# A change to a kernel

A Trainium2 kernel in Tile for eight cores. Each change is traced through the code before it is run; then its result is given, and at the end why.

## The inputs

From the reference program:

~~~python
kernel_name = 'mk_conv_seq_d1_conv_nchw256_8f67ee'
_drawn_inputs = setup_float32
def setup_float32(seed: int = 0):
    np.random.seed(seed)
    _w = jnp.asarray
    def _rec_inputs():
        import jax
        import jax.numpy as jnp
        _gk = jax.random.key(0)
        x = 7.22e-05 + 1 * jax.random.normal(jax.random.fold_in(_gk, 1), (32, 256, 32, 32), jnp.float32)
        return x
    x = _rec_inputs()
    def _L0_conv_setup():
        import jax, jax.numpy as jnp
        import numpy as np
        GROUPS = 8
        EPS = 1e-05
        def _group_norm(x, w, b):
            B, C, H, W = x.shape
            xr = x.reshape(B, GROUPS, C // GROUPS, H, W)
            mean = xr.mean(axis=(2, 3, 4), keepdims=True)
            var = xr.var(axis=(2, 3, 4), keepdims=True)
            h = (xr - mean) * jax.lax.rsqrt(var + EPS)
            h = h.reshape(B, C, H, W)
            return h * w[None, :, None, None] + b[None, :, None, None]
        key = jax.random.key(0)
        ks = jax.random.split(key, 4)
        B, C, H, W = (32, 256, 32, 32)
        x = jax.random.normal(ks[0], (B, C, H, W), dtype=jnp.float32)
        norm_w = jnp.ones((C,), dtype=jnp.float32)
        norm_b = jnp.zeros((C,), dtype=jnp.float32)
        qkv_w = jax.random.normal(ks[1], (3 * C, C), dtype=jnp.float32) * (1.0 / np.sqrt(C))
        qkv_b = jnp.zeros((3 * C,), dtype=jnp.float32)
        proj_w = jax.random.normal(ks[2], (C, C), dtype=jnp.float32) * (1.0 / np.sqrt(C))
        proj_b = jnp.zeros((C,), dtype=jnp.float32)
        return {'x': x, 'norm_w': norm_w, 'norm_b': norm_b, 'qkv_w': qkv_w, 'qkv_b': qkv_b, 'proj_w': proj_w, 'proj_b': proj_b}
    _L0_conv_all = _L0_conv_setup()
    _L0_conv_in = {k: v for k, v in _L0_conv_all.items() if k in ('norm_w', 'norm_b', 'qkv_w', 'qkv_b', 'proj_w', 'proj_b', )}
    del _L0_conv_all
    return {
        "x": x,
        "L0_conv_norm_w": _L0_conv_in["norm_w"],
        "L0_conv_norm_b": _L0_conv_in["norm_b"],
        "L0_conv_qkv_w": _L0_conv_in["qkv_w"],
        "L0_conv_qkv_b": _L0_conv_in["qkv_b"],
        "L0_conv_proj_w": _L0_conv_in["proj_w"],
        "L0_conv_proj_b": _L0_conv_in["proj_b"],
    }
def setup_float32(seed=0):
    import zlib
    import numpy as np
    out = dict(_drawn_inputs(seed))
    spreads = {'L0_conv_norm_w': (1.0, 0.2),
     'L0_conv_norm_b': (0.0, 0.1),
     'L0_conv_qkv_b': (0.0, 0.1),
     'L0_conv_proj_b': (0.0, 0.1)}
    factors = {}
    for name, (base, spread) in spreads.items():
        noise = np.random.default_rng([zlib.crc32(name.encode()), seed]).standard_normal(out[name].shape)
        drawn = base * np.exp(spread * noise) if base else spread * noise
        out[name] = jnp.asarray(drawn.astype(out[name].dtype))
    for name, factor in factors.items():
        out[name] = (out[name] * factor).astype(out[name].dtype)
    return out
def setup_inputs():
    return {k: jnp.asarray(v).astype(jnp.bfloat16) for k, v in setup_float32(0).items()}
~~~

## The kernel

This version passes the check below.

~~~python
import itertools
from concourse import mybir
from concourse import bass
from concourse.libnrt import PhysicalAddress, get_dma_mask_from_physical, logical_to_physical_core_id
from concourse.masks import make_identity
BF = mybir.dt.bfloat16
F32 = mybir.dt.float32
ALU = mybir.AluOpType
ACTF = mybir.ActivationFunctionType
ENG = mybir.EngineType
NB = 4
BLOCKS = [(b, q, 512) for b in range(NB - 1) for q in (0, 512)][:-1]
BLOCKS += [(NB - 2, q, 256) for q in (512, 768)]
BLOCKS += [(NB - 1, q, 256) for q in range(0, 1024, 256)]
NCH = len(BLOCKS)
WHOLE = 4
OWN_SEM = NCH - 2
CHUNKS = [c for n in range(NCH) for c in ([(n, (0, 1))] if n < WHOLE else [(n, (0,)), (n, (1,))])]
LN_SAFE = 40.0
def input_shard_spec():
    return {}
def target_of(arm):
    rank = arm.logical % 8
    pa = PhysicalAddress.from_phys(
        logical_to_physical_core_id(arm.logical - rank, arm.node_id_4), node_id=arm.node_id_4
    )
    return rank, pa
def kernel(tc, ins, outs):
    nc = tc.nc
    x = ins["x"].rearrange("b c h w -> b c (h w)")
    out = outs[0].rearrange("b c h w -> b c (h w)")
    with (
        tc.sbuf_pool(name="big", bufs=1) as big,
        tc.sbuf_pool(name="work", bufs=2) as work,
        tc.psum_pool(name="ps", bufs=2) as ps,
        tc.manual_schedule(engines={ENG.PE, ENG.Activation, ENG.DVE, ENG.Pool, ENG.SP}),
    ):
        land = [big.tile([128, 7, 2, nq] if n < WHOLE else [128, 2, 7, nq], BF, name=f"land{n}") for n, (_, _, nq) in enumerate(BLOCKS[:-1])]
        nq = BLOCKS[-1][2]
        tail0 = big.tile([128, 7, nq], BF, name="tail0")
        tail1 = big.tile([128, 7, nq + NCH], BF, name="tail1")
        final = big.tile([128, 2 * nq + NCH], BF, name="final")
        flags = tail1[:, :, nq:]
        mine = final[:, 2 * nq:]
        xt = [big.tile([128, 2, 1024], BF, name=f"xt{b}") for b in range(NB)]
        wqkv = big.tile([128, 6, 256], BF, name="wqkv")
        wp = big.tile([128, 2, 256], BF, name="wp")
        vrow = big.tile([14, 128], BF, name="vrow")
        nc.scalar.preload_act_table_set("natural_log_exp_and_others")
        for arm in tc.SwitchCoreId([ENG.SP, ENG.Activation], n=128):
            src = x[arm.logical % 8 * NB].rearrange("(h p) n -> p h n", p=128)
            nc.sync.dma_start(out=xt[0][:, 0:1], in_=src[:, 0:1])
            for i in range(2):
                nc.scalar.dma_start(out=xt[0][:, 1:2, i * 512:(i + 1) * 512], in_=src[:, 1:2, i * 512:(i + 1) * 512])
        def load_vec(eng, r0, name):
            src = ins[name].rearrange("(t p) -> t p", p=128)
            eng.dma_start(out=vrow[r0:r0 + src.shape[0], :], in_=src)
        w_src = ins["L0_conv_qkv_w"].rearrange("(t p) c -> p t c", p=128)
        load_vec(nc.sync, 0, "L0_conv_norm_w")
        nc.sync.dma_start(out=wqkv[:, 0:4], in_=w_src[:, 0:4])
        nc.sync.dma_start(out=wqkv[:, 4:6], in_=w_src[:, 4:6])
        nc.sync.dma_start(out=wp[:], in_=ins["L0_conv_proj_w"].rearrange("(t p) c -> p t c", p=128))
        warm = big.tile([128, 256], BF, name="warm")
        nc.vector.memset(warm[:], 0.0)
        ident = big.tile([128, 128], BF, name="ident")
        make_identity(nc, ident[:])
        load_vec(nc.gpsimd, 2, "L0_conv_norm_b")
        load_vec(nc.gpsimd, 4, "L0_conv_qkv_b")
        load_vec(nc.gpsimd, 10, "L0_conv_proj_b")
        G = big.tile([128, 128], F32, name="G")
        nc.vector.memset(G[:], 0.0)
        for g in range(4):
            eng = nc.vector if g < 2 else nc.gpsimd
            eng.memset(G[32 * g:32 * g + 32, 32 * g:32 * g + 32], 1.0 / 32)
        ones = big.tile([128, 128], BF, name="ones")
        nc.gpsimd.memset(ones[:], 1.0)
        spare = work.tile([128, 8, 512], BF, name="P", tag="P")
        junk = spare[:, 0:2, :].rearrange("p a n -> p (a n)")
        nc.gpsimd.memset(flags, 0.0)
        def mm_tile(dt=F32, n=512):
            return ps.tile([128, n], dt, name="mm", tag="mm", bufs=4)
        def sp_tile(dt=F32, n=2 * 512):
            return ps.tile([128, n], dt, name="sp", tag="sp", bufs=2)
        wps = sp_tile(F32, 512)
        def warm_up(k):
            for _ in range(2 * k):
                nc.tensor.matmul(wps[:, 0:256], lhsT=warm[:, 0:128], rhs=warm[:, 0:256], start=True, stop=True)
        warm_up(9)
        M32 = big.tile([128, 2, 256], F32, name="M32")
        Mbf = big.tile([128, 2, 256], BF, name="Mbf")
        W32 = big.tile([128, 2, 256], F32, name="W32")
        Wbf = big.tile([128, 2, 256], BF, name="Wbf")
        wpT = big.tile([128, 2, 256], BF, name="wpT")
        vec = big.tile([128, 12], F32, name="vec")
        vecb = big.tile([128, 12], BF, name="vecb")
        cst = big.tile([128, 4], F32, name="cst")
        vt = [big.tile([128, 8, 256], BF, name=f"vt{i}") for i in range(2)]
        state = [dict() for _ in range(NB)]
        late = []
        def flush():
            todo = sorted(late, key=lambda t: t[0])
            late.clear()
            for _, f in todo:
                f()
        def moments(bs):
            mv = work.tile([128, 2, len(bs), 2], F32, name="mv", tag=f"mv{len(bs)}", bufs=1)
            for i, b in enumerate(bs):
                state[b].update(mv=mv[:, :, i, :], all=mv)
        def stats_dve(b, h):
            s = state[b]
            st = work.tile([128, 2, 6], F32, name="st", tag="st")
            for i in range(2):
                nc.vector.bn_stats(st[:, i, :], xt[b][:, h, i * 512:(i + 1) * 512])
            nc.vector.bn_aggr(s["mv"][:, :, h], st[:].rearrange("p a s -> p (a s)"))
            mean, square = s["mv"][:, 0, h:h + 1], s["mv"][:, 1, h:h + 1]
            nc.vector.scalar_tensor_tensor(square, mean, mean, square, op0=ALU.mult, op1=ALU.add)
        def stats_act(b, h):
            s = state[b]
            nc.scalar.activation(junk, xt[b][:, h, :], ACTF.Identity, scale=1.0 / 1024,
                                 accum_out=s["mv"][:, 0, h:h + 1])
            nc.scalar.activation(junk, xt[b][:, h, :], ACTF.Square, scale=1.0 / 32,
                                 accum_out=s["mv"][:, 1, h:h + 1])
        Gbf = big.tile([128, 128], BF, name="Gbf")
        def split(bs):
            m = 4 * len(bs)
            state[bs[0]]["terms"] = terms = work.tile([128, 3, m], BF, name="terms", tag=f"terms{m}", bufs=1)
            rest = state[bs[0]]["all"][:].rearrange("p s b h -> p (s b h)")
            for i in range(3):
                nc.gpsimd.tensor_copy(terms[:, i, :], rest)
                if i < 2:
                    left = work.tile([128, m], F32, name="left", tag=f"left{m}")
                    nc.gpsimd.tensor_tensor(left[:], rest, terms[:, i, :], op=ALU.subtract)
                    rest = left[:]
        def group(bs, first=None, meanwhile=None):
            m = 2 * len(bs)
            gps = mm_tile(F32, 2 * m)
            if len(bs) > 1:
                for i in range(3):
                    nc.tensor.matmul(gps[:], lhsT=Gbf[:], rhs=state[bs[0]]["terms"][:, i, :], start=(i == 0), stop=(i == 2))
            else:
                nc.tensor.matmul(gps[:], lhsT=G[:], rhs=state[bs[0]]["all"][:].rearrange("p s b h -> p (s b h)"),
                                 start=True, stop=True)
            if first:
                first()
            v2, r, a, gm = (work.tile([128, m], F32, name=k, tag=f"{k}{m}") for k in ("v2", "r", "a", "gm"))
            mb = work.tile([128, m], BF, name="mb", tag=f"mb{m}")
            nc.vector.tensor_copy(gm[:], gps[:, 0:m])
            nc.vector.tensor_mul(v2[:], gm[:], gm[:])
            nc.vector.scalar_tensor_tensor(v2[:], gps[:, m:2 * m], 1e-5, v2[:], op0=ALU.add, op1=ALU.subtract)
            nc.scalar.activation(v2[:], v2[:], ACTF.Ln)
            nc.scalar.activation(r[:], v2[:], ACTF.Exp, scale=-0.5)
            nc.gpsimd.tensor_copy(mb[:], gm[:])
            if meanwhile:
                meanwhile()
            for i, b in enumerate(bs):
                hs = slice(2 * i, 2 * i + 2)
                nc.gpsimd.tensor_tensor(a[:, hs], r[:, hs], vec[:, 0:2], op=ALU.mult)
                state[b].update(r=r[:, hs], a=a[:, hs], mb=mb[:, hs])
        def scale_one(b, key, src, urgent=False):
            s = state[b]
            s[key] = dst = work.tile([128, 2, 256], BF, name=key, tag=key)
            for h in range(2):
                if urgent:
                    nc.vector.tensor_scalar(dst[:, h, :], src[:, h, :], s["r"][:, h:h + 1], vec[:, h:h + 1],
                                            op0=ALU.mult, op1=ALU.mult)
                else:
                    eng = nc.vector if key == "Mb" else nc.gpsimd
                    eng.tensor_scalar_mul(dst[:, h, :], src[:, h, :], s["a"][:, h:h + 1])
        def offset(b, key, w, k):
            s = state[b]
            ups = mm_tile(F32, 2)
            for h in range(2):
                for c in range(2):
                    nc.tensor.matmul(ups[:, h:h + 1], lhsT=s[w][:, c, h * 128:(h + 1) * 128],
                                     rhs=s["mb"][:, c:c + 1], start=(c == 0), stop=(c == 1))
            s[key] = u = work.tile([128, 2], F32, name=key, tag=key, bufs=3)
            nc.vector.tensor_sub(u[:], cst[:, 2 * k:2 * k + 2], ups[:])
            if k == 0:
                nc.vector.tensor_mul(u[:], u[:], s["a"])
        def proj_t(b, q, h):
            s = state[b]
            if "t" not in s:
                s["t"] = work.tile([128, 2, 1024], BF, name="t", tag="t")
            p = mm_tile()
            for c in range(2):
                nc.tensor.matmul(p[:], lhsT=s["Mb"][:, c, h * 128:(h + 1) * 128],
                                 rhs=xt[b][:, c, q * 512:(q + 1) * 512], start=(c == 0), stop=(c == 1))
            return p
        def evac_t(b, q, h, p):
            s = state[b]
            dst = s["t"][:, h, q * 512:(q + 1) * 512]
            if h:
                nc.vector.tensor_scalar(dst, p[:], s["a"][:, h:h + 1], s["ut"][:, h:h + 1],
                                        op0=ALU.mult, op1=ALU.add)
            else:
                nc.scalar.activation(dst, p[:], ACTF.Identity, scale=s["a"][:, h:h + 1], bias=s["ut"][:, h:h + 1])
        def proj_v(b, j):
            s = state[b]
            p = mm_tile()
            for jj in range(2):
                for c in range(2):
                    nc.tensor.matmul(p[:, jj * 256:(jj + 1) * 256],
                                     lhsT=xt[b][:, c, (2 * j + jj) * 128:(2 * j + jj + 1) * 128],
                                     rhs=s["Wb"][:, c, :], start=(c == 0), stop=(c == 1))
            dst = vt[b % 2][:, 2 * j:2 * j + 2, :]
            copy = nc.vector.tensor_copy if j % 2 else nc.scalar.copy
            late.append((0, lambda: copy(dst, p[:].rearrange("p (j n) -> p j n", j=2))))
        blk = [dict() for _ in range(NCH)]
        def scores(n):
            b, q0, nq = BLOCKS[n]
            s = state[b]
            P = work.tile([128, 8, nq], BF, name="P", tag="P")
            A = work.tile([128, 2, nq], BF, name="A", tag="A")
            D = work.tile([128, nq], BF, name="D", tag="D")
            blk[n].update(P=P, D=D)
            def add(k):
                if k == 1:
                    nc.vector.tensor_add(A[:], P[:, 0:2, :], P[:, 2:4, :])
                else:
                    nc.vector.tensor_add(A[:], A[:], P[:, 2 * k:2 * k + 2, :])
            def fold():
                nc.vector.tensor_add(D[:], A[:, 0, :], A[:, 1, :])
            g = 1024 // nq
            for k in range(8 // g):
                sp = sp_tile()
                for jj in range(g):
                    j = g * k + jj
                    for c in range(2):
                        nc.tensor.matmul(sp[:, jj * nq:(jj + 1) * nq], lhsT=xt[b][:, c, j * 128:(j + 1) * 128],
                                         rhs=s["t"][:, c, q0:q0 + nq], start=(c == 0), stop=(c == 1))
                flush()
                nc.scalar.activation(P[:, g * k:g * k + g, :], sp[:].rearrange("p (j n) -> p j n", j=g),
                                     ACTF.Exp, scale=1.0 / 16)
                for m in range(g * k // 2, g * (k + 1) // 2):
                    if m and (n < NCH - 1 or m == 1):
                        late.append((1.2 if m == 3 else 1, lambda m=m: add(m)))
                        if m == (1 if n == NCH - 1 else 3):
                            late.append((1.4, fold))
                yield
        def attend(n, cc):
            b, q0, nq = BLOCKS[n]
            P, D = blk[n]["P"], blk[n]["D"]
            last = n == NCH - 1
            if last:
                og = [final[:, 0:nq], final[:, nq:2 * nq]]
            else:
                og = work.tile([128, 2, nq], BF, name="og" if n < OWN_SEM else f"og{n}", tag="og" if n < OWN_SEM else f"og{n}",
                               bufs=3 if n < OWN_SEM else 1)
                blk[n]["og"] = og
                og = [og[:, 0, :], og[:, 1, :]]
            rz = work.tile([128, 512], F32, name="rz", tag="rz")
            def invert(zb):
                ln = work.tile([128, 512], F32, name="ln", tag="ln")
                nc.scalar.activation(ln[:, 0:nq], zb[:, 0:nq], ACTF.Ln)
                nc.scalar.activation(rz[:, 0:nq], ln[:, 0:nq], ACTF.Exp, scale=-1.0)
                late.append((1 if last else 3, lambda: nc.vector.tensor_reduce(
                    mine[:, n:n + 1], ln[:, 0:nq], axis=mybir.AxisListType.X, op=ALU.max, apply_absolute_value=True)))
            if n >= OWN_SEM:
                first = 0 if last else 1
                xu = big.tile([128, 2 - first, nq], F32, name=f"xu{n}")
                for h in range(first, 2):
                    nc.gpsimd.tensor_scalar(xu[:, h - first, :], xt[b][:, h, q0:q0 + nq], state[b]["uo"][:, h:h + 1], None, op0=ALU.add)
            def finish(h, p):
                o = work.tile([128, 512], F32, name="o", tag="o")
                if last or (h and n >= OWN_SEM):
                    cuts = [slice(q, q + nq // 2) for q in (0, nq // 2)]
                    parts = p
                    for c, part in zip(cuts, parts):
                        nc.vector.tensor_mul(o[:, c], part, rz[:, c])
                    for c in cuts:
                        nc.vector.tensor_tensor(og[h][:, c], o[:, c], xu[:, h - first, c], op=ALU.add)
                    ship(n, (h,), cc)
                    return
                nc.vector.tensor_mul(o[:, 0:nq], p[:, 0:nq], rz[:, 0:nq])
                def complete():
                    nc.vector.scalar_tensor_tensor(og[h], o[:, 0:nq], state[b]["uo"][:, h:h + 1],
                                                   xt[b][:, h, q0:q0 + nq], op0=ALU.add, op1=ALU.add)
                    hs = next(hs for m, hs in CHUNKS if m == n and h in hs)
                    if h == hs[-1]:
                        ship(n, hs, cc)
                return complete
            def finish_between():
                done = []
                at = (1.3, 1.5) if n == NCH - 3 else (2, 2)
                late.append((at[0], lambda: done.append(finish(1, p))))
                late.append((at[1], lambda: done[0]()))
            def row_sums():
                zb = mm_tile()
                parts = [D[:], *(P[:, j, :] for j in range(4, 8))] if last else [D[:]]
                for i, part in enumerate(parts):
                    nc.tensor.matmul(zb[:, 0:nq], lhsT=ones[:], rhs=part, start=(i == 0), stop=(i == len(parts) - 1))
                late.append((0, lambda: invert(zb)))
            def by_halves(h):
                half = nq // 2
                ends = [mm_tile(F32, half) for _ in range(2)]
                for i, p in enumerate(ends):
                    for j in range(8):
                        nc.tensor.matmul(p[:], lhsT=vt[b % 2][:, j, h * 128:(h + 1) * 128],
                                         rhs=P[:, j, i * half:(i + 1) * half], start=(j == 0), stop=(j == 7))
                    if i:
                        late.append((2, lambda: finish(h, [p[:] for p in ends])))
                    yield
            if last:
                row_sums()
            for h in range(2):
                if last or (h and n >= OWN_SEM):
                    yield from by_halves(h)
                    continue
                p = mm_tile()
                for jq in range(2):
                    for j in range(4 * jq, 4 * jq + 4):
                        nc.tensor.matmul(p[:, 0:nq], lhsT=vt[b % 2][:, j, h * 128:(h + 1) * 128], rhs=P[:, j, :],
                                         start=(j == 0), stop=(j == 7))
                        if (n, h, j) == (NCH - 2, 0, 5):
                            row_sums()
                    if h == 0 and jq == 1:
                        if n < NCH - 2:
                            row_sums()
                        late.append((2, lambda p=p: (finish(0, p) or (lambda: None))()))
                    elif h == jq == 1:
                        finish_between()
                    yield
        owed = []
        def ship(n, hs, cc):
            b, q0, nq = BLOCKS[n]
            k = CHUNKS.index((n, hs))
            h0, h1 = hs[0], hs[-1] + 1
            last = n == NCH - 1
            if last:
                src, dst = ((final[:, 0:nq], tail0[:]), (final[:, nq:], tail1[:]))[h0]
                own, lands = final[:, 0:2 * nq].rearrange("p (h n) -> p h n", h=2), [dst[:, :, 0:nq]]
            else:
                og = blk[n]["og"]
                src, dst = (og[:], land[n][:]) if n < WHOLE else (og[:, h0, :], land[n][:, h0])
                own = og[:]
                lands = [land[n][:, :, h] if n < WHOLE else land[n][:, h] for h in hs]
            if h1 == 2:
                nc.sync.dma_start(out=out[b, :, q0:q0 + nq].rearrange("(h p) n -> p h n", p=128), in_=own)
            out_r = out.rearrange("(r b) (h p) n -> b h p r n", b=NB, p=128)
            def store(eng, r0, r1):
                for h, t in zip(hs, lands):
                    eng.dma_start(out=out_r[b, h, :, r0:r1, q0:q0 + nq], in_=t[:, r0 - 1:r1 - 1])
            split, end = n >= NCH - 2, (n, hs) == CHUNKS[-1]
            parts = [(1, 4, cc.sems[k]), (4, 8, cc.sems[k + 4])] if split else [(1, 8, cc.sems[k])]
            def expect(arm, r0, r1, sem):
                tot = 0
                for r in range(r0, r1):
                    peer = logical_to_physical_core_id(arm.logical + r, arm.node_id_4)
                    tot += get_dma_mask_from_physical(peer, arm.pa.phys).bit_count()
                cc.wait_inc(sem, tot, acquire=[dst[:, r0 - 1:r1 - 1]])
            if split and (last or h0):
                owed.append((nc.scalar, expect, store, *parts[0]))
            if last or not split:
                owed.append((nc.sync, expect, store, *parts[-1]))
            if last and not end:
                engines = [ENG.Pool]
            else:
                engines = [ENG.Pool, ENG.SP, ENG.Activation] if end else [ENG.Pool, ENG.SP]
            for arm in tc.SwitchCoreId(engines, n=128):
                rank, pa = target_of(arm)
                if rank:
                    mask = get_dma_mask_from_physical(arm.pa.phys, pa.phys)
                    done = cc.sems[len(CHUNKS) + 4 + (mask.bit_count() == 16)] if n >= OWN_SEM else None
                    sem = next(sem for r0, r1, sem in parts if r0 <= rank < r1)
                    cc.remote_dma(dst[:, rank - 1], src, remote_sem=sem, pid=pa.pnc, routing_id=pa.rid,
                                  dma_engine_mask=mask, local_sem=done)
                    if done is not None:
                        cc.wait_inc(done, mask.bit_count(), acquire_for_writing=[src], block_collective=end)
                else:
                    if n == 0:
                        cc.wait_entry_barrier(synchronizes=[*(t[:] for t in land), tail0[:], tail1[:]])
                    if split and not last:
                        for part in parts[h0:]:
                            expect(arm, *part)
                            store(nc.sync, *part[:2])
                    elif end or not last:
                        for eng, wait, put, r0, r1, sem in owed:
                            wait(arm, r0, r1, sem)
                            put(eng, r0, r1)
            if end or not split:
                owed.clear()
        def run(*streams):
            todo = [[0, k, g] for k, g in streams]
            first = todo[0]
            while todo:
                st = min(todo, key=lambda t: (t[0] + (0.1 if t is first else 0.5)) / t[1])
                st[0] += 1
                if next(st[2], "end") == "end" or st[0] == st[1]:
                    for _ in st[2]:
                        pass
                    todo.remove(st)
        with tc.collective(replica_groups=[list(range(8))], shared_outs=[*(t[:] for t in land), tail0[:], tail1[:]], sems=len(CHUNKS) + 6) as cc:
            moments([0])
            stats_act(0, 0)
            stats_dve(0, 1)
            for b in range(1, NB):
                nc.vector.memset(xt[b][:, 0:2, 0:1], 0.0)
            for arm in tc.SwitchCoreId([ENG.SP], n=128):
                for b in range(1, NB):
                    nc.sync.dma_start(out=xt[b][:], in_=x[arm.logical % 8 * NB + b].rearrange("(h p) n -> p h n", p=128))
            mps = [mm_tile(F32, 256), sp_tile(F32, 256)]
            def product(h, o):
                nc.tensor.matmul(mps[h][:], lhsT=wqkv[:, o, h * 128:(h + 1) * 128], rhs=wqkv[:, 2 + o, :],
                                 start=(o == 0), stop=(o == 1))
            tps = mm_tile(BF)
            product(1, 0)
            product(1, 1)
            vps = mm_tile(BF, 16)
            nc.tensor.transpose(vps[:, 0:12], vrow[0:12, :], ident[0:12, 0:12])
            nc.vector.tensor_copy(vec[:], vps[:, 0:12])
            nc.scalar.activation(W32[:, 1, :], mps[1][:], ACTF.Copy, scale=vec[:, 1:2])
            def other_half():
                product(0, 0)
                product(0, 1)
                for o in range(2):
                    for t in range(2):
                        nc.tensor.transpose(tps[:, o * 256 + t * 128:o * 256 + (t + 1) * 128],
                                            wp[:, t, o * 128:(o + 1) * 128], ident[:])
                nc.scalar.copy(M32[:, 0, :], mps[0][:])
            def cast():
                nc.vector.tensor_copy(wpT[:], tps[:].rearrange("p (h n) -> p h n", h=2))
                nc.gpsimd.tensor_copy(vecb[:], vec[:])
                nc.vector.tensor_copy(Mbf[:, 1, :], mps[1][:])
                nc.gpsimd.tensor_copy(Mbf[:, 0, :], M32[:, 0, :])
            group([0], other_half, cast)
            warm_up(3)
            gw = mm_tile()
            for h in range(2):
                for o in range(2):
                    nc.tensor.matmul(gw[:, h * 256:(h + 1) * 256], lhsT=wqkv[:, 4 + o, h * 128:(h + 1) * 128],
                                     rhs=wpT[:, o, :], start=(o == 0), stop=(o == 1))
            cps = mm_tile(F32, 2)
            for h in range(2):
                hs = slice(h * 128, (h + 1) * 128)
                for o in range(2):
                    nc.tensor.matmul(cps[:, h:h + 1], lhsT=wqkv[:, 2 + o, hs], rhs=vecb[:, 4 + o:5 + o],
                                     start=(o == 0), stop=False)
                for c in range(2):
                    nc.tensor.matmul(cps[:, h:h + 1], lhsT=Mbf[:, c, hs], rhs=vecb[:, 2 + c:3 + c],
                                     start=False, stop=(c == 1))
            s = state[0]
            s["Mb"] = work.tile([128, 2, 256], BF, name="Mb", tag="Mb")
            nc.vector.tensor_scalar(s["Mb"][:, 0, :], M32[:, 0, :], s["r"][:, 0:1], vec[:, 0:1], op0=ALU.mult, op1=ALU.mult)
            nc.scalar.activation(s["Mb"][:, 1, :], W32[:, 1, :], ACTF.Copy, scale=s["r"][:, 1:2])
            nc.vector.tensor_copy(cst[:, 0:2], cps[:])
            nc.scalar.copy(W32[:], gw[:].rearrange("p (h n) -> p h n", h=2))
            offset(0, "ut", "Mb", 0)
            p00 = proj_t(0, 0, 0)
            p01 = proj_t(0, 0, 1)
            evac_t(0, 0, 0, p00)
            nc.scalar.copy(M32[:, 1, :], mps[1][:])
            evac_t(0, 0, 1, p01)
            p10 = proj_t(0, 1, 0)
            p11 = proj_t(0, 1, 1)
            evac_t(0, 1, 0, p10)
            scale_one(0, "Wb", W32, True)
            evac_t(0, 1, 1, p11)
            nc.gpsimd.tensor_copy(Wbf[:], W32[:])
            nc.gpsimd.tensor_copy(Gbf[:], G[:])
            def const_v():
                cps = mm_tile(F32, 2)
                for h in range(2):
                    hs = slice(h * 128, (h + 1) * 128)
                    for o in range(2):
                        nc.tensor.matmul(cps[:, h:h + 1], lhsT=wpT[:, o, hs], rhs=vecb[:, 8 + o:9 + o],
                                         start=(o == 0), stop=False)
                    for c in range(2):
                        nc.tensor.matmul(cps[:, h:h + 1], lhsT=Wbf[:, c, hs], rhs=vecb[:, 2 + c:3 + c],
                                         start=False, stop=(c == 1))
                nc.vector.tensor_add(cst[:, 2:4], cps[:], vec[:, 10:12])
                offset(0, "uo", "Wb", 1)
                yield
            def stats(b, bs):
                if b == bs[0]:
                    moments(bs)
                for h in range(2):
                    stats_dve(b, h)
                    if h and b == bs[-1] and len(bs) > 1:
                        split(bs)
                    yield
            def pause():
                yield
            def groups(bs):
                group(bs)
                yield
            def scales(b):
                scale_one(b, "Mb", M32)
                scale_one(b, "Wb", W32)
                yield
            def make_t(b):
                for q in range(2):
                    for h in range(2):
                        if q + h == 0:
                            p = proj_t(b, 0, 0)
                            offset(b, "ut", "Mb", 0)
                        else:
                            p = proj_t(b, q, h)
                        late.append((0, lambda q=q, h=h, p=p: evac_t(b, q, h, p)))
                        yield
            def make_v(b):
                for j in range(4):
                    proj_v(b, j)
                    if b and j == 1:
                        offset(b, "uo", "Wb", 1)
                    yield
            def s_len(n):
                return 8 * BLOCKS[n][2] // 1024
            for n in range(NCH):
                b, q0, nq = BLOCKS[n]
                if n == 2:
                    flush()
                streams = [(s_len(n), scores(n))]
                if n:
                    streams.append((4, attend(n - 1, cc)))
                if n == 0:
                    streams.append((5, itertools.chain(make_v(0), const_v())))
                    streams.append((3, itertools.chain(pause(), stats(1, [1]))))
                elif n == 1:
                    streams.append((8, itertools.chain(pause(), groups([1]), pause(), scales(1), make_t(1))))
                    streams.append((2, stats(2, [2, 3])))
                elif q0 == 0:
                    if b < NB - 1:
                        streams.append((4, make_v(b)))
                    else:
                        streams.append((2, vs))
                    if n == 2:
                        streams.append((5, itertools.chain(stats(3, [2, 3]), pause(), pause(), groups([2, 3]))))
                    elif b + 1 < NB:
                        streams.append((1, scales(b + 1)))
                elif q0 >= 512 and b + 1 < NB:
                    if q0 == 512:
                        ts = make_t(b + 1)
                    if n == 3:
                        streams.append((6, itertools.chain(scales(2), pause(), ts)))
                        run(*streams)
                        continue
                    streams.append((nq // 128, itertools.islice(ts, nq // 128)))
                    if q0 > 512:
                        vs = make_v(b + 1)
                        streams.append((2, itertools.islice(vs, 2)))
                run(*streams)
            for _ in attend(NCH - 1, cc):
                flush()
            top = big.tile([128, 2], F32, name="top")
            safe = big.tile([128, 1], mybir.dt.int32, name="safe")
            nc.vector.tensor_reduce(top[:, 0:1], flags, axis=mybir.AxisListType.XY, op=ALU.max)
            nc.vector.tensor_reduce(top[:, 1:2], mine, axis=mybir.AxisListType.X, op=ALU.max)
            nc.vector.tensor_scalar(safe[:], top[:, 0:1], top[:, 1:2], LN_SAFE, op0=ALU.max, op1=ALU.is_le)
        def redo(b):
            xf = xt[0]
            nc.sync.dma_start(out=xf[:], in_=x[bass.ds(b, 1)].rearrange("o (h p) n -> p (o h) n", p=128))
            k = 0
            s = state[0] = dict()
            moments([k])
            for h in range(2):
                stats_dve(k, h)
            group([k])
            scale_one(k, "Mb", M32)
            scale_one(k, "Wb", W32)
            offset(k, "ut", "Mb", 0)
            offset(k, "uo", "Wb", 1)
            for q in range(2):
                for h in range(2):
                    evac_t(k, q, h, proj_t(k, q, h))
            for j in range(4):
                proj_v(k, j)
                flush()
            with tc.For_i(0, 1024, 128) as q0:
                qs = bass.ds(q0, 128)
                sp = sp_tile()
                for g in range(2):
                    for c in range(2):
                        nc.tensor.matmul(sp[:, g * 512:(g + 1) * 512], lhsT=s["t"][:, c, qs],
                                         rhs=xf[:, c, g * 512:(g + 1) * 512], start=(c == 0), stop=(c == 1))
                m = work.tile([128, 1], F32, name="m", tag="m")
                z = work.tile([128, 1], F32, name="z", tag="z")
                nc.vector.tensor_reduce(m[:], sp[:], axis=mybir.AxisListType.X, op=ALU.max)
                nc.vector.tensor_scalar_mul(m[:], m[:], -1.0 / 16)
                both = work.tile([128, 8, 512], BF, name="P", tag="P")
                P = both[:, 0:2, :].rearrange("p a n -> p (a n)")
                PT = both[:, 2:4, :].rearrange("p a n -> p (a n)")
                nc.scalar.activation(P, sp[:], ACTF.Exp, scale=1.0 / 16, bias=m[:], accum_out=z[:])
                nc.vector.reciprocal(z[:], z[:])
                nc.vector.tensor_scalar_mul(P, P, z[:])
                pp = sp_tile(BF, 1024)
                for j in range(8):
                    nc.tensor.transpose(pp[:, j * 128:(j + 1) * 128], P[:, j * 128:(j + 1) * 128], ident[:])
                nc.scalar.copy(PT, pp[:])
                og = work.tile([128, 2, 128], BF, name="og", tag="og", bufs=3)
                for h in range(2):
                    av = mm_tile()
                    for j in range(8):
                        nc.tensor.matmul(av[:, 0:128], lhsT=vt[k % 2][:, j, h * 128:(h + 1) * 128],
                                         rhs=PT[:, j * 128:(j + 1) * 128], start=(j == 0), stop=(j == 7))
                    nc.vector.scalar_tensor_tensor(og[:, h, :], av[:, 0:128], s["uo"][:, h:h + 1], xf[:, h, qs],
                                                   op0=ALU.add, op1=ALU.add)
                nc.sync.dma_start(out=out[bass.ds(b, 1), :, qs].rearrange("o (h p) n -> p (o h) n", p=128), in_=og[:])
        ok = nc.values_load(safe[0:1, 0:1], min_val=0, max_val=1)
        with tc.If(ok == 0, preferred_fallthrough_block=False):
            with tc.For_i(0, NB * 8, 1) as b:
                redo(b)
~~~

## The check

Each version is built for the chip and then run in the instruction-level simulator with its race detector on. The run must end, and the outputs must be finite and agree with the reference within bounds. A version can fail by a data race, a semaphore race, a deadlock, NaN or inf, wrong values, a read of memory that it has not written, or a refusal by the build. The simulator fills memory that was never written with NaN and refuses most reads of bytes that still belong to an earlier tile. Tile gives a tile its slot at its first write; tiles of one tag take their slots in the order in which the code first writes them, while other ready work may be reordered; a deadlock over slots is found when the kernel is built.

## Change 1, to the kernel above

~~~diff
--- before.py
+++ after.py
@@ -287,6 +287,11 @@
             def row_sums():
                 zb = mm_tile()
                 parts = [D[:], *(P[:, j, :] for j in range(4, 8))] if last else [D[:]]
+                if len(parts) == 1:
+                    w = nq // 2
+                    for i in range(2):
+                        nc.tensor.matmul(zb[64 * i:64 * i + 64, 0:w], lhsT=ones[:, 0:64], rhs=D[:, i * w:(i + 1) * w], start=True, stop=True)
+                    parts = []
                 for i, part in enumerate(parts):
                     nc.tensor.matmul(zb[:, 0:nq], lhsT=ones[:], rhs=part, start=(i == 0), stop=(i == len(parts) - 1))
                 late.append((0, lambda: invert(zb)))
~~~

### Trace

1. The diff has one hunk, inside `row_sums()` of `attend`. For every block but the last (`len(parts) == 1`), the single matmul `ones[:]` by `D[:]` into `zb[:, 0:nq]` gives way to two matmuls. They write `zb[0:64, 0:w]` and `zb[64:128, 0:w]` with `w = nq // 2`, `lhsT=ones[:, 0:64]`, and `rhs` the first or second half of `D`. Then `parts = []` makes the old loop empty. The PSUM tag is `mm` (4 bufs, one bank each). No semaphore or slot count changes.

2. Shapes. For n=0, nq=512 and w=256. `lhsT` is [128, 64], `rhs` is [128, 256], so the output is [64, 256]; `zb[0:64, 0:256]` and `zb[64:128, 0:256]` match. For n=5 (nq=256), w=128 and the outputs are [64, 128]. Operands start at partition 0 with K=128. The output start partitions are 0 and 64, both legal column-tile positions for M=64. Nothing here calls for a refusal.

3. Are the two start flags in one bank a hazard? The Trainium skill's PSUM page says `first_mm` clears bits over the bank times the quadrants that the matmul writes. Matmul i=0 covers quadrants 0 and 1; i=1 covers quadrants 2 and 3. Neither group accumulates further, so neither flag harms a sum. Both have the same row tile (K=128), and different column tiles may access one bank at once. That suspicion closes on the disjoint quadrants.

4. What does the new bank hold? Partitions 0..63 of columns 0..w-1 hold the sums of D over columns 0..w-1. Partitions 64..127 of the same columns hold the sums for queries w..2w-1. Columns w..nq-1 of `zb` receive no write in this version, on any partition.

5. Who reads it? `late.append((0, lambda: invert(zb)))` runs `nc.scalar.activation(ln[:, 0:nq], zb[:, 0:nq], ACTF.Ln)`. For n=0 this reads columns 0..511 on all 128 partitions, while only columns 0..255 were written. `invert` has no edit, and `rz[:, 0:nq]` is then used in `nc.vector.tensor_mul(o[:, 0:nq], p[:, 0:nq], rz[:, 0:nq])`. The layout was packed by the producer, but no consumer unpacks it.

6. Could the unwritten half be covered by something else? `zb = mm_tile()` asks for a fresh tile with shape [128, 512] F32, one bank of tag `mm`. The tag's slots have rotated through earlier tiles: `mps[0]`, `tps`, `vps`, `gps`, the projections and others. Columns 256..511 of that bank therefore hold bytes of an earlier tile such as a `proj_v` or `proj_t` output, or were never written. The stated check refuses most reads of bytes that still belong to an earlier tile, and fills memory never written with NaN. Between `mm_tile()` and `invert` the only writes to `zb` are the two new matmuls.

7. Is the read reached? In the run for n=1, `attend(0, cc)` is streamed. With h=0, jq=1 and n < NCH-2, `row_sums()` is called and `invert(zb)` is queued at priority 0. The next `flush()` from `scores(1)` emits it. The activation depends on the two matmuls only, and no later writer fills the other columns. So the first `invert`, block 0, already meets it on every core.

8. A middle and a late trip. n=5 has nq=256, w=128: columns 128..255 are read unwritten. n=NCH-2: BLOCKS has 5 entries of 512, then 2 and 4 of 256, so NCH=11; n=9 calls `row_sums()` after j=5 and has the same gap with nq=256. At n=10 `last` is true, `parts` has 5 entries and the old loop runs with `zb[:, 0:nq]` fully written; it is untouched.

9. Had stale bytes been accepted, the values would still be wrong. `rz[64:128, 0:w]` would scale query columns 0..w-1 by the sums of queries w..nq-1, and `Ln` of stale projections, often negative, would give NaN. Both lie downstream of the read in step 5.

10. Race check: PE writes `zb`, ACT reads it afterwards, with the dependency tracked on the tile and the overlap of columns 0..w-1. Slot release still follows the ACT read. `D` is read by PE twice rather than once, after `fold`. No ordering is lost, and slot order of tag `mm` is unchanged, so no deadlock arises.

11. Weighing: the packed sums occupy half of the columns, while `invert` reads all of `nq`. The unwritten half is met at the first `invert`, on any schedule, before NaN or wrong values can reach an output. The forecast is a refused read of bytes not written under this tile; NaN is the second possibility, and wrong values come third.

Verdict before the run: it reads memory that it has not written, or goes out of bounds (chance of passing: 2 in 100).

### Result

The version read memory that it had not written, or went out of bounds.

~~~text
concourse.bass_interp.WorkerFailure: Worker process crashed during simulation: 1 (exit code 1), 2 (exit code 1), 3 (exit code 1), 4 (exit code 1), 5 (exit code 1), 6 (exit code 1), 7 (exit code 1), 8 (exit code 1)
Worker 1 raised RuntimeError: Attempt to read data for psum tensor mm_1183 (id: 28) accessed memory that's potentially conflicting with
- mm_1063 (line 81, id: 15)
~~~

## Trying a fix

Step 5 found it: `invert` reads `zb[:, 0:nq]`, but only columns below `w` are written. `mm_1183` is a `zb`; `mm_1063` (line 81, id 15) is its slot's earlier tile. `Ln` must unpack both halves onto all partitions, so that `rz` and `mine`, later read at partition 0, cover every query.

~~~diff
--- before.py
+++ after.py
@@ -252,5 +252,11 @@
             def invert(zb):
                 ln = work.tile([128, 512], F32, name="ln", tag="ln")
-                nc.scalar.activation(ln[:, 0:nq], zb[:, 0:nq], ACTF.Ln)
+                if last:
+                    nc.scalar.activation(ln[:, 0:nq], zb[:, 0:nq], ACTF.Ln)
+                else:
+                    w = nq // 2
+                    for i in range(2):
+                        for j in range(2):
+                            nc.scalar.activation(ln[64 * j:64 * j + 64, i * w:(i + 1) * w], zb[64 * i:64 * i + 64, 0:w], ACTF.Ln)
                 nc.scalar.activation(rz[:, 0:nq], ln[:, 0:nq], ACTF.Exp, scale=-1.0)
                 late.append((1 if last else 3, lambda: nc.vector.tensor_reduce(
~~~

Each `Ln` now reads only a written half, and the four outputs tile `ln[:, 0:nq]` exactly, so `Exp`, `rz` and the guard keep their old values and layout. No tile or semaphore is added. The new risk is that two of the four activations read at partition 0 and write at 64, or the reverse, which the build might refuse. A wrong treatment of the two start flags could also show only now. Both seem less likely than a pass. Chance of passing: 87 in 100.

The patched version passed the check.

The run confirms that the build accepts `Ln` from partition 0 to 64 and back; the patched version was not run on a chip. The patch cures the fault and keeps both packed matmuls. It gives up one `Ln` for four in all blocks but the last. "Each `Ln` now reads only a written half" is false for the last block, which reads all of `zb[:, 0:nq]`. The message names no instruction, but the passing run bears out that "`mm_1183` is a `zb`": the patch changes only how `invert` reads `zb`.

## Why change 1 failed

The deciding rule, that most reads of bytes that still belong to an earlier tile are refused, comes from the stated check. Before the change the matmul wrote `zb[:, 0:nq]` on all 128 partitions, just what `invert` reads.

A chip would be harmed (not run): `Ln` would take old PSUM data for half of the queries. Partitions 64 to 127 would also apply the second half's sums to the first half's columns.

The trace in hindsight. The forecast before the first run was right, and steps 4 and 5 decided it. The message settles step 6's doubt whether the unwritten half counts as another tile's bytes or as never written: for the reported read it is another tile's. Step 9's "often negative" is a guess about stale data, not run. Its second fault, sums of queries `w` to `nq - 1` applied to columns 0 to `w - 1`, is absent from the patched version, because `Ln` carries each half's sums to its own columns on all partitions.

To carry over. When a change packs a matmul's output into fewer columns and more partition groups of a PSUM tile, compare the written rectangle with each reader's slice, and check that each reader takes every partition's value for the right column.
